# Per-head output sums for the later token blocks: the PSUM layout of the head matmuls and the evacuation by ScalarE and VectorE

A Trainium2 kernel in raw Bass, reviewed for correctness before it was run.

## The reference

~~~python
import numpy as np
import jax
import jax.numpy as jnp
def _softmax(x, axis=-1):
    return jax.nn.softmax(x, axis=axis)
def _gelu(x):
    return jax.nn.gelu(x, approximate=True)
def _silu(x):
    return jax.nn.silu(x)
def _sigmoid(x):
    return jax.nn.sigmoid(x)
def _layernorm(x, axis=-1, eps=1e-05):
    m = jnp.mean(x, axis=axis, keepdims=True)
    v = jnp.var(x, axis=axis, keepdims=True)
    return (x - m) / jnp.sqrt(v + eps)
def _scatter_add(tgt, idx, src, axis=0):
    return tgt.at[idx].add(src)
def _segment_sum(src, seg, n):
    return jax.ops.segment_sum(src, seg, n)
kernel_name = 'mk_lm_tower_d1_tok_ids2048_r4_e46c6d'
def setup_inputs(seed: int=0):
    np.random.seed(seed)
    _w = jnp.asarray
    def _rec_inputs():
        import jax
        import jax.numpy as jnp
        _rk = jax.random.key(seed)
        x = jax.random.randint(jax.random.fold_in(_rk, 1), (16, 256), 0, 128, jnp.int32)
        return x
    x = _rec_inputs()
    def _L0_tok_setup():
        import jax, jax.numpy as jnp
        import numpy as np
        VOCAB = 128
        D_VIS = 512
        D_TXT = 512
        EPS = 1e-06
        VOCAB_OFFSET = 0
        def rms_norm(x, weight, eps):
            xf = x.astype(jnp.float32)
            var = jnp.mean(xf * xf, axis=-1, keepdims=True)
            normed = xf * jax.lax.rsqrt(var + eps)
            if weight is not None:
                normed = normed * weight.astype(jnp.float32)
            return normed.astype(x.dtype)
        key = jax.random.key(seed)
        k_ids, k_emb, k_w, k_proj = jax.random.split(key, 4)
        input_ids = jax.random.randint(k_ids, (8, 1024), 0, VOCAB, dtype=jnp.int64)
        emb_table = jax.random.normal(k_emb, (VOCAB, D_VIS), dtype=jnp.float32) * 0.02
        norm_weight = jnp.ones((D_VIS,), dtype=jnp.float32) + 0.01 * jax.random.normal(k_w, (D_VIS,), dtype=jnp.float32)
        proj_weight = jax.random.normal(k_proj, (D_TXT, D_VIS), dtype=jnp.float32) * 0.02
        return {'input_ids': input_ids, 'emb_table': emb_table, 'norm_weight': norm_weight, 'proj_weight': proj_weight}
    _L0_tok_all = _L0_tok_setup()
    _L0_tok_in = {k: v for k, v in _L0_tok_all.items() if k in ('emb_table', 'norm_weight', 'proj_weight')}
    del _L0_tok_all
    def _L0_attn_setup():
        import jax, jax.numpy as jnp
        import numpy as np
        B, T, HID = (1, 512, 512)
        H = 16
        D = HID // H
        EPS = 1e-05
        def _layer_norm(x, eps=1e-05):
            mu = jnp.mean(x, axis=-1, keepdims=True)
            var = jnp.mean((x - mu) ** 2, axis=-1, keepdims=True)
            return (x - mu) * jax.lax.rsqrt(var + eps)
        def _feature_map(x, gamma, beta):
            return _layer_norm(x * gamma + beta)
        key = jax.random.key(seed)
        ks = jax.random.split(key, 8)
        s = HID ** (-0.5)
        return {'hidden_states': jax.random.normal(ks[0], (B, T, HID), jnp.float32), 'Wq': jax.random.normal(ks[1], (HID, HID), jnp.float32) * s, 'Wk': jax.random.normal(ks[2], (HID, HID), jnp.float32) * s, 'Wv': jax.random.normal(ks[3], (HID, HID), jnp.float32) * s, 'Wo': jax.random.normal(ks[4], (HID, HID), jnp.float32) * s, 'gamma': 1.0 + 0.1 * jax.random.normal(ks[5], (D,), jnp.float32), 'beta': 0.1 * jax.random.normal(ks[6], (D,), jnp.float32)}
    _L0_attn_all = _L0_attn_setup()
    _L0_attn_in = {k: v for k, v in _L0_attn_all.items() if k in ('Wq', 'Wk', 'Wv', 'Wo', 'gamma', 'beta')}
    del _L0_attn_all
    def _L0_ffn_setup():
        import jax, jax.numpy as jnp
        import numpy as np
        HIDDEN = 512
        INTER = 2048
        SCALE = 64.0
        def fwht(x):
            orig_shape = x.shape
            n = orig_shape[-1]
            x = x.reshape(-1, n)
            h = 1
            while h < n:
                x = x.reshape(-1, n // (2 * h), 2, h)
                a, b = (x[:, :, 0, :], x[:, :, 1, :])
                x = jnp.stack([a + b, a - b], axis=2).reshape(-1, n)
                h *= 2
            return (x / jnp.sqrt(jnp.asarray(n, x.dtype))).reshape(orig_shape)
        key = jax.random.key(seed)
        ks = jax.random.split(key, 8)
        inp = jax.random.normal(ks[0], (4, 512, HIDDEN), dtype=jnp.float32)
        SU_ug = jnp.where(jax.random.bernoulli(ks[1], 0.5, (HIDDEN,)), 1.0, -1.0).astype(jnp.float32)
        SU_dp = jnp.where(jax.random.bernoulli(ks[2], 0.5, (INTER,)), 1.0, -1.0).astype(jnp.float32)
        Wscale_ug = jax.random.uniform(ks[3], (2 * INTER,), jnp.float32, 0.5, 1.5)
        Wscale_dp = jax.random.uniform(ks[4], (HIDDEN,), jnp.float32, 0.5, 1.5)
        W_up = jax.random.normal(ks[5], (INTER, HIDDEN), dtype=jnp.float32) * 0.02
        W_gate = jax.random.normal(ks[6], (INTER, HIDDEN), dtype=jnp.float32) * 0.02
        W_down = jax.random.normal(ks[7], (HIDDEN, INTER), dtype=jnp.float32) * 0.02
        return {'input': inp, 'SU_ug': SU_ug, 'SU_dp': SU_dp, 'Wscale_ug': Wscale_ug, 'Wscale_dp': Wscale_dp, 'W_up': W_up, 'W_gate': W_gate, 'W_down': W_down}
    _L0_ffn_all = _L0_ffn_setup()
    _L0_ffn_in = {k: v for k, v in _L0_ffn_all.items() if k in ('SU_ug', 'SU_dp', 'Wscale_ug', 'Wscale_dp', 'W_up', 'W_gate', 'W_down')}
    del _L0_ffn_all
    return {'x': x, 'L0_tok_emb_table': _L0_tok_in['emb_table'], 'L0_tok_norm_weight': _L0_tok_in['norm_weight'], 'L0_tok_proj_weight': _L0_tok_in['proj_weight'], 'L0_attn_Wq': _L0_attn_in['Wq'], 'L0_attn_Wk': _L0_attn_in['Wk'], 'L0_attn_Wv': _L0_attn_in['Wv'], 'L0_attn_Wo': _L0_attn_in['Wo'], 'L0_attn_gamma': _L0_attn_in['gamma'], 'L0_attn_beta': _L0_attn_in['beta'], 'L0_ffn_SU_ug': _L0_ffn_in['SU_ug'], 'L0_ffn_SU_dp': _L0_ffn_in['SU_dp'], 'L0_ffn_Wscale_ug': _L0_ffn_in['Wscale_ug'], 'L0_ffn_Wscale_dp': _L0_ffn_in['Wscale_dp'], 'L0_ffn_W_up': _L0_ffn_in['W_up'], 'L0_ffn_W_gate': _L0_ffn_in['W_gate'], 'L0_ffn_W_down': _L0_ffn_in['W_down']}
def reference(x, L0_tok_emb_table, L0_tok_norm_weight, L0_tok_proj_weight, L0_attn_Wq, L0_attn_Wk, L0_attn_Wv, L0_attn_Wo, L0_attn_gamma, L0_attn_beta, L0_ffn_SU_ug, L0_ffn_SU_dp, L0_ffn_Wscale_ug, L0_ffn_Wscale_dp, L0_ffn_W_up, L0_ffn_W_gate, L0_ffn_W_down):
    import jax
    import jax.numpy as jnp
    def _L0_tok_ref(input_ids, emb_table, norm_weight, proj_weight):
        import jax, jax.numpy as jnp
        import numpy as np
        VOCAB = 128
        D_VIS = 512
        D_TXT = 512
        EPS = 1e-06
        VOCAB_OFFSET = 0
        def rms_norm(x, weight, eps):
            xf = x.astype(jnp.float32)
            var = jnp.mean(xf * xf, axis=-1, keepdims=True)
            normed = xf * jax.lax.rsqrt(var + eps)
            if weight is not None:
                normed = normed * weight.astype(jnp.float32)
            return normed.astype(x.dtype)
        hard_emb = emb_table[input_ids - VOCAB_OFFSET]
        hard_emb_norm = rms_norm(hard_emb, norm_weight, EPS)
        proj = jnp.einsum('bsd,ed->bse', hard_emb_norm, proj_weight)
        return rms_norm(proj, None, EPS)
    def _L0_attn_ref(hidden_states, Wq, Wk, Wv, Wo, gamma, beta):
        import jax, jax.numpy as jnp
        import numpy as np
        B, T, HID = (1, 512, 512)
        H = 16
        D = HID // H
        EPS = 1e-05
        def _layer_norm(x, eps=1e-05):
            mu = jnp.mean(x, axis=-1, keepdims=True)
            var = jnp.mean((x - mu) ** 2, axis=-1, keepdims=True)
            return (x - mu) * jax.lax.rsqrt(var + eps)
        def _feature_map(x, gamma, beta):
            return _layer_norm(x * gamma + beta)
        b, t, _ = hidden_states.shape
        q = (hidden_states @ Wq.T).reshape(b, t, H, D)
        k = (hidden_states @ Wk.T).reshape(b, t, H, D)
        v = (hidden_states @ Wv.T).reshape(b, t, H, D)
        q = _feature_map(q, gamma, beta)
        k = _feature_map(k, gamma, beta)
        q = q * D ** (-0.5)
        attn = jnp.einsum('bqhd,bkhd->bhqk', q, k) ** 2
        mask = jnp.tril(jnp.ones((t, t), dtype=bool))
        attn = jnp.where(mask, attn, 0.0)
        o = jnp.einsum('bhqk,bkhd->bqhd', attn, v)
        z = jnp.sum(attn, axis=-1)
        o = o / (jnp.swapaxes(z, 1, 2)[..., None] + EPS)
        o = o.reshape(b, t, H * D)
        return o @ Wo.T
    def _L0_ffn_ref(input, SU_ug, SU_dp, Wscale_ug, Wscale_dp, W_up, W_gate, W_down):
        import jax, jax.numpy as jnp
        import numpy as np
        HIDDEN = 512
        INTER = 2048
        SCALE = 64.0
        def fwht(x):
            orig_shape = x.shape
            n = orig_shape[-1]
            x = x.reshape(-1, n)
            h = 1
            while h < n:
                x = x.reshape(-1, n // (2 * h), 2, h)
                a, b = (x[:, :, 0, :], x[:, :, 1, :])
                x = jnp.stack([a + b, a - b], axis=2).reshape(-1, n)
                h *= 2
            return (x / jnp.sqrt(jnp.asarray(n, x.dtype))).reshape(orig_shape)
        n = SU_ug.shape[0]
        x = input.reshape(-1, n)
        x = fwht(x * SU_ug) / SCALE
        x_up = x @ W_up.T * (Wscale_ug[:INTER] * SCALE)
        x_gate = x @ W_gate.T * (Wscale_ug[INTER:] * SCALE)
        x = jax.nn.silu(x_gate) * x_up
        x = fwht(x * SU_dp) / SCALE
        x = x @ W_down.T * (Wscale_dp * SCALE)
        return x.reshape(input.shape)
    h = _L0_tok_ref(x, L0_tok_emb_table, L0_tok_norm_weight, L0_tok_proj_weight)
    h = h + _L0_attn_ref(_layernorm(h, axis=-1), L0_attn_Wq, L0_attn_Wk, L0_attn_Wv, L0_attn_Wo, L0_attn_gamma, L0_attn_beta)
    h = h + _L0_ffn_ref(_layernorm(h, axis=-1), L0_ffn_SU_ug, L0_ffn_SU_dp, L0_ffn_Wscale_ug, L0_ffn_Wscale_dp, L0_ffn_W_up, L0_ffn_W_gate, L0_ffn_W_down)
    return h
_drawn_inputs = setup_inputs
def setup_inputs(seed=0):
    import zlib
    import numpy as np
    out = dict(_drawn_inputs(seed))
    spreads = {}
    factors = {}
    for name, (base, spread) in spreads.items():
        noise = np.random.default_rng([zlib.crc32(name.encode()), seed]).standard_normal(out[name].shape)
        drawn = base * np.exp(spread * noise) if base else spread * noise
        out[name] = jnp.asarray(drawn.astype(out[name].dtype))
    for name, factor in factors.items():
        out[name] = (out[name] * factor).astype(out[name].dtype)
    return out
~~~

## The kernel before

This version passed the check below.

Parts that the change does not touch are left out, as marked.

~~~python
from contextlib import ExitStack
import concourse.bass as bass
from concourse import mybir
ALU = mybir.AluOpType
ACT = mybir.ActivationFunctionType
AX = mybir.AxisListType
F32 = mybir.dt.float32
F16 = mybir.dt.float16
I32 = mybir.dt.int32
U32 = mybir.dt.uint32
P = 128
SLOTS = 32
W_TOP = 2.0 ** 12
V_TOP = 2.0 ** 10
A_TOP = 2.0 ** 10
TINY = 1e-30
EXPONENT = 0x7F800000
RING = 3
TURNED = 12
UNIT_AT = tuple(range(1, 13))
UNITS_BESIDE = 10
SQUARES_AT = {j: (3, j) for j in range(4)} | {8 + j: (4 + j // 4, j % 4) for j in range(8)}
WO_SQUARES_AT = (4, 5, 6, 7)
WO_UNIT_AT = (13, 14, 15, 16)
DOWN_SQUARES = (4, 3, 3, 2, 2, 2)
BOUND_BESIDE, FIT_BESIDE = 1, 6
MIXED_BEFORE = 4
MIX_BESIDE = (1, 2, 3, 3, 4, 5, 5, 6, 7, 7, 9, 10)
SPLIT_BESIDE = (9, 10, 10, 11, 11, 12, 12, 13, 13, 14, 14, 15, 15, 16, 16, 17)
HADA_BESIDE = (11, 12, 13, 14, 15, 16, 16, 17, 17, 18, 18, 19, 19, 20, 21, 22)
DOWN_ORDER = (3, 2, 0, 1)
SUMS_AT = (4, 8, 12, 15)
ROWS_AT = (17, 19, 21, 23)
WO_AT = (18, 20, 22, 24)
X_LOW_AT = (20, 22, 24, 26)
X_MIX_AT = (23, 25, 27, 29)
FETCH_AT = {0: ((1, 0), (1, 1)), 1: ((1, 2), (1, 3)), 3: ((2, 0), (2, 1)), 4: ((2, 2), (2, 3)),
            7: ((3, 0), (3, 1)), 8: ((3, 2), (3, 3))}
NEXT_AT = (12, 14, 18, 25)
# ... lines 40 to 54 left out
def fetched(n, q, m):
    if q == 0:
        return 0, 4 * (n - 2) + m
    return 1 + m, 3 * (n - 2) + q - 1
def by_matmul(n):
    return isinstance(n, int) and n < 2
def first(n):
    return isinstance(n, int) and n == 0
def tower(nc, x, emb, norm_w, proj_w, wq, wk, wv, wo, gamma, beta, su_ug, su_dp, wsc_ug, wsc_dp,
          w_up, w_gate, w_down, c_square, c_half, c_column, out):
    VOCAB, D = emb.shape
    BATCH, SEQ = x.shape
    DH = gamma.shape[0]
    H = D // DH
    INTER = w_up.shape[0]
    DC = D // P
    FT = INTER // P
    T = 512
    NB = BATCH * SEQ // T
    QUADS = H // 4
    GROUPS = 2 * INTER // 512
    UNITS = GROUPS * DC
    D_UNITS = FT
    PARAMS = 8 * 16
# ... lines 79 to 87 left out
    with ctx:
        def sb(name, shape, dt=F32):
            return ctx.enter_context(nc.sbuf_tensor(name, shape, dt))
        def sem(name):
            return ctx.enter_context(nc.semaphore(name))
        h_table = nc.dram_tensor("h_table", [VOCAB, D], F32, kind="Internal").ap()
        att_tables = [nc.dram_tensor(f"att_table{q}", [VOCAB, 8 * P], F16, kind="Internal").ap() for q in range(QUADS)]
# ... lines 95 to 119 left out
        PB = [p_even, p16]
# ... lines 121 to 149 left out
        HID = [words(hid[:, i // 2, 8 * (i % 2):8 * (i % 2) + 8, :].rearrange("p a b -> p (a b)")) for i in range(4)]
        GU = [words(wgu[:, n, :, :, :, :].rearrange("p a b c d -> p (a b c d)")) for n in range(GROUPS)]
        WD = [words(wd[:, i, :, :, :, :].rearrange("p q a b c -> p (q a b c)")) for i in range(DC)]
        OT, XT = [words(t[:, :, :, :].rearrange("p a b c -> p (a b c)")) for t in (oT, xT)]
        P16 = words(p16[:, :, :, :].rearrange("p a b c -> p (a b c)"))
        H1A, late = [h1[:, i, :, :].rearrange("p a b -> p (a b)") for i in range(2)]
        small_raw = [v.rearrange("p (a b) -> p a b", a=4) for v in (XT, P16, H1A, HID[2], HID[3])]
        small_t = [v.rearrange("p (a b) -> p a b", a=4) for v in (OT, WD[0], WD[1], OT)]
        emb_s, embn, nw_b, h_tok = [HID[0][:, 512 * i:512 * i + 512] for i in range(4)]
        x1, xTf, qk = HID[1][:, 0:512], HID[1][:, 512:1024], HID[1][:, 1024:2048]
        qk2, ones = XT[:, 0:1024], late[:, 1664:1792]
        qkT = H1A[:, 0:1024]
        sq = HID[0].rearrange("p (a b) -> p a b", a=4)
        raw = [v.rearrange("p (i d) -> p i d", i=4) for v in GU]
        gb, stat = cnt[:, 0:64], cnt[:, 64:192]
        prm = wide[0:52, 0:128]
        stage = [late[:, 512 * i:512 * i + 512].bitcast(F16).rearrange("p (l d) -> p l d", l=2) for i in range(RING)]
        v_diag = late[:, 1024:1536].rearrange("p (a b) -> p a b", a=4)
        unit_diag = [late[:, 128 * i:128 * i + 128] for i in range(4)]
        p16_odd = hid[:, 0, 0:8, :].rearrange("p (l j) t -> p l j t", l=2)
        ident, hada = late[:, 1536:1664], late[:, 1664:1792]
        ss, rn, rnp, inv = [late[:, 1792 + 32 * i:1824 + 32 * i] for i in range(4)]
        eb, eb2, ssd, st4, red, ssw = [late[:, 1920 + 16 * i:1936 + 16 * i] for i in range(6)]
        banks = [ctx.enter_context(nc.psum_tensor(f"bank{i}", [P, 512], F32)) for i in range(8)]
        GATE, UP = banks[0:2], banks[2:4]
        Y = banks[0:4]
        PICK = banks[4:6]
        COUNT = banks[7]
        HEADS = [banks[6 + i][:, 0:8 * (DH + 1)].rearrange("p (i d) -> p i d", d=DH + 1) for i in range(2)]
        WOUT = banks[6:8]
        UP0 = [banks[2 + s % 2 if s < 10 else 2] for s in range(FT)]
        D_HADA = [banks[3] if HADA_BESIDE[v] < FT else banks[4 + v % 2] for v in range(16)]
        COUNT0 = banks[2]
        SUMS = banks[3]
        BOUND = [banks[3][:, 0:1], banks[7][:, 500:501], banks[7][:, 501:502]]
        TURN_SMALL = [banks[4], banks[5], banks[0], banks[1]] * 3 + [banks[0], banks[3]] * 2
        TURN = banks[0:3]
        VT, PROJ, QKV, QK_TURN, SCORE = banks[6], banks[7], [banks[7], banks[6], banks[1]], banks[4:6], banks[4:8]
        names = """c_land e_land nw_land p_land w_land0 w_land1 w_land2 w_land3 par_land h_stored
        gu_land0 gu_land1 gu_land2 gu_land3 gu_land4 gu_land5 gu_land6 gu_land7 d_land0 d_land1 d_land2 d_land3
        ids_land idc_land hrow_land stored
        dve_step pool_step
        emb_ss emb_n t_ready t_copied vt_ready vt_copied proj_ready tok_ready x1_ready qk_ready v_ready
        prm_ready prm_copied hada16_ready
        feat_ready score_ready a_sq a_hi a_lo v_hi v_lo wo_hi wo_lo wo_scale wo_sum
        wv_sq wv_ss wv_diag wo_sq pow_asked pow_given qk_turned qk_copied
        gu_ss gu_rn gu_pow gu_scaled turned st_diag st_scaled st_hi st_lo st_low turn_land0 turn_land1 turn_land2
        d_ss d_mix sc_ready bound_asked bound_sum bound_low bound_pow bound_done split_scaled
        d_hada d_hi d_lo oT_land xn_land
        tab_stored idp_land pg_land0 pg_land1 pg_land2 pg_land3 pg_land4 pt_land0 pt_land1 pt_land2 pt_land3 pt_land4 ps_done
        onehotT_ready onehot_ready count_ready count_copied picked p_done ph_done pl_done
        heads_ready den_done rden_done o_done oh_done ol_done o_flipped oT_done
        wo_ready h1_done bn_done mv_done ve_done rstd_done xs_done xa_done xm_done xh_done xl_done
        flip_ready xc_done xhada_ready xThi_done xT_done
        gate_ready up_ready silu_done a_done ah_done al_done y_ready y_done y_last_done""".split()
        S = {n: sem(n) for n in names}
        def column(n):
            return 4 * (n // 2) + FT * (n % 2)
        def unit_place(u):
            return 2 * (u // 8) + u % 2, u // 2 % 4
        def unit_raw(x):
            if x < UNITS:
                n, i = unit_place(x)
                return raw[n][:, i, :]
            v = x - UNITS
            return WD[DOWN_ORDER[v % 4]][:, 512 * (v // 4):512 * (v // 4) + 512]
        def unit_scale(x):
            if x < UNITS:
                n, i = unit_place(x)
                return rn[:, column(n) + i:column(n) + i + 1]
            dt = DOWN_ORDER[(x - UNITS) % 4]
            return wsd_s[:, dt:dt + 1]
        def unit_home(x):
            if x < UNITS:
                n, i = unit_place(x)
                return wgu[:, n, i, :, :, :].rearrange("p l k f -> p (l k) f")
            v = x - UNITS
            return wd[:, DOWN_ORDER[v % 4], v // 4, :, :, :].rearrange("p l f d -> p (l f) d")
        def turning(x):
# ... lines 229 to 244 left out
        def _(sp):
# ... lines 246 to 260 left out
            small_load(1)
            nc.sync.dma_start(ids_b[:, :], x_rows[0:1, :].broadcast_to([P, T])).then_inc(S["ids_land"], 16)
            nc.sync.dma_start(ids_c[:, :], x_cols[0, :, :]).then_inc(S["idc_land"], 16)
            small_load(2)
# ... lines 265 to 275 left out
            def load_ids_rows(n):
                sp.wait_ge(S["c_land"], 16)
                sp.wait_ge(S["onehotT_ready"], n)
                nc.sync.dma_start(ids_b[:, :], x_rows[n:n + 1, :].broadcast_to([P, T])).then_inc(S["ids_land"], 16)
            def store_tables():
                sp.wait_ge(S["a_lo"], 4)
# ... lines 282 to 287 left out
            def p_turn(n, q, m):
# ... lines 289 to 293 left out
                if n == 2 and q == 1 and m == 0:
                    sp.wait_ge(S["heads_ready"], 2 * QUADS)
                elif m == 0 and (n, q) != (2, 0):
                    sp.wait_ge(S["heads_ready"], QUADS * n + q - 1)
                nc.sync.dma_start_transpose(PB[q % 2][:, :, :, m * P:(m + 1) * P].rearrange("p l j t -> p (l j) t"),
                                            stages[way]).then_inc(S[f"pt_land{way}"], 16)
# ... lines 300 to 310 left out
            def o_turn(n, q):
                if q == 0:
                    sp.wait_ge(S["wo_ready"], 4 * n)
                sp.wait_ge(S["ol_done"], QUADS * n + q + 1)
                nc.sync.dma_start_transpose(oT[:, q, :, :].rearrange("p l (m t) -> p (l m) t", t=P),
                                            o16.rearrange("p l d -> p (l d)")).then_inc(S["oT_land"], 16)
            def x_turn(n, m):
                sp.wait_ge(S["xl_done"], 4 * n + m + 1)
                sp.wait_ge(S["xhada_ready"], 4 * n + m)
                nc.sync.dma_start_transpose(xn16.rearrange("p (k t) -> p k t", t=P),
# ... lines 321 to 381 left out
        def _(pool):
# ... lines 383 to 448 left out
            def head_low(n, q):
                pool.wait_ge(S["oh_done"], QUADS * n + q + 1)
                nc.gpsimd.tensor_tensor(o16[:, 1, :], wide[:, :], o16[:, 0, :], ALU.subtract)\
                    .then_inc(S["ol_done"], 1)
# ... lines 453 to 517 left out
        def _(dve):
# ... lines 519 to 530 left out
            def pair_norm(g):
                dve.wait_ge(S["gu_ss"], 8 * g + 8)
                nc.vector.tensor_scalar(pair_columns(ss, g), pair_columns(ss, g), TINY, None, ALU.max).then_inc(S["gu_rn"], 1)
            def pair_scale(g):
                dve.wait_ge(S["gu_pow"], g + 1)
# ... lines 536 to 539 left out
            def unit_diagonal(x):
# ... lines 541 to 543 left out
                dve.wait_ge(S["gu_scaled"], x // 8 + 1)
                nc.vector.tensor_scalar(unit_diag[x % 4], ident, unit_scale(x), None, ALU.mult).then_inc(S["st_diag"], 1)
            def unit_low(x):
                dve.wait_ge(S["st_hi"], x + 1)
# ... lines 548 to 606 left out
            def fit_scale():
# ... lines 608 to 612 left out
                link(nc.vector.reciprocal(gl[:, 15:16], gl[:, 12:13]))
                nc.vector.tensor_scalar(k_d, gl[:, 15:16], 2.0 ** -24 / INTER ** 0.5, None, ALU.mult).then_inc(S["bound_done"], 1)
            def ids(n):
                if by_matmul(n):
# ... lines 617 to 627 left out
                if by_matmul(n):
                    dve.wait_ge(S["heads_ready"], QUADS * n)
                for c in range(4):
                    last = nc.vector.tensor_scalar((onehot0 if by_matmul(n) else onehot)[:, c, :], iota_row, ids_f[:, c:c + 1], None, ALU.is_equal)
# ... lines 632 to 636 left out
            nc.vector.memset(val[:, 0, :, DH:DH + 1], 1.0)
            nc.vector.memset(val[:, 1, :, DH:DH + 1], 0.0).then_inc(S["v_lo"], 1)
            dve.wait_ge(S["emb_ss"], 1)
            nc.vector.tensor_scalar(stat[:, 0:1], stat[:, 10:11], 1.0 / D, 1e-6, ALU.mult, ALU.add).then_inc(S["pow_asked"], 1)
            dve.wait_ge(S["nw_land"], 16)
            dve.wait_ge(S["pow_given"], 1)
# ... lines 643 to 645 left out
            dve.wait_ge(S["emb_ss"], 2)
            nc.vector.tensor_scalar(stat[:, 2:3], stat[:, 11:12], 1.0 / D, 1e-6, ALU.mult, ALU.add).then_inc(S["pow_asked"], 1)
            dve.wait_ge(S["pow_given"], 2)
            nc.vector.tensor_scalar(h_tok, PROJ[:, :], stat[:, 3:4], None, ALU.mult).then_inc(S["tok_ready"], 1)
            dve.wait_ge(S["tok_ready"], 1)
            link(nc.vector.bn_stats(bn[:, :], h_tok))
            link(nc.vector.bn_aggr(mv[:, :], bn[:, :]))
            nc.vector.tensor_scalar(stat[:, 4:5], mv[:, 1:2], 1e-5, None, ALU.add).then_inc(S["pow_asked"], 1)
            dve.wait_ge(S["pow_given"], 3)
            nc.vector.tensor_scalar(x1, h_tok, mv[:, 0:1], stat[:, 5:6], ALU.subtract, ALU.mult).then_inc(S["x1_ready"], 1)
            dve.wait_ge(S["t_ready"], 8)
            ids(0)
            dve.wait_ge(S["wv_sq"], 4)
            nc.vector.tensor_scalar(vn[:, 0:4], vn[:, 12:16], TINY, None, ALU.max).then_inc(S["wv_ss"], 1)
            def heads(v, n=H):
                return v.rearrange("p (h d) -> p h d", d=DH)
# ... lines 662 to 665 left out
            def features(i):
# ... lines 667 to 675 left out
                link(nc.vector.reduce_sum(var, heads(b), AX.X))
                nc.vector.tensor_scalar(var, var, 1.0 / DH, 1e-5, ALU.mult, ALU.add).then_inc(S["pow_asked"], 1)
            def features_scaled(i):
                dve.wait_ge(S["pow_given"], 4 + i)
# ... lines 680 to 712 left out
            def wo_fit():
# ... lines 714 to 716 left out
                link(nc.vector.reciprocal(gl[:, 4:5], gl[:, 2:3]))
                nc.vector.tensor_scalar(k_o, gl[:, 4:5], 2.0 ** -15 / V_TOP, None, ALU.mult).then_inc(S["wo_scale"], 1)
            def wo_low(k):
                dve.wait_ge(S["wo_hi"], k + 1)
                nc.vector.scalar_tensor_tensor(wo_t[:, 1, k, :], TURN[(TURNED + k) % 3][:, :], vn[:, k:k + 1], wo_t[:, 0, k, :],
                                               ALU.mult, ALU.subtract).then_inc(S["wo_lo"], 1)
            def product(n, s):
                if s < H:
                    i = H * n + s
                    if by_matmul(n):
                        dve.wait_ge(S["picked"], i + 1)
                        if s == 0:
                            dve.wait_ge(S["count_copied"], n + 1)
                        if i >= 2:
                            dve.wait_ge(S["pl_done"], i - 1)
                        nc.vector.tensor_tensor(prod[:, s % 2, :], PICK[s % 2][:, :], cnt[:, :], ALU.mult)\
                            .then_inc(S["p_done"], 1)
                    else:
                        halves_of = p_pair(n, s)
                        if s % 4 == 0:
                            for m in range(4) if s else (3,):
                                way, g = fetched(n, s // 4, m)
                                dve.wait_ge(S[f"pt_land{way}"], 16 * g + 16)
                        if s == 1:
                            dve.wait_ge(S["xhada_ready"], 4 * n)
                        dve.wait_ge(S["pl_done"], i - 1)
                        nc.vector.tensor_tensor(prod[:, s % 2, :], halves_of[:, 0, s % 4, :], halves_of[:, 1, s % 4, :], ALU.add)\
                            .then_inc(S["ps_done"], 1)
                        if s == 0:
                            dve.wait_ge(S["count_copied"], n + 1)
                        dve.wait_ge(S["ps_done"], i - 2 * H + 1)
                        nc.vector.tensor_tensor(prod[:, s % 2, :], prod[:, s % 2, :], cnt[:, :], ALU.mult)\
                            .then_inc(S["p_done"], 1)
            def head_rows(n, q):
                i = QUADS * n + q
                dve.wait_ge(S["heads_ready"], i + 1)
                for k in range(2):
                    z = HEADS[k][:, :, DH:DH + 1].rearrange("p (m h) a -> p m (h a)", m=2)
                    last = nc.vector.tensor_tensor(zr[:, 2 * k:2 * k + 2, :], z,
                                                   eps_col.rearrange("p (m a) -> p m a", a=1).broadcast_to([P, 2, 4]),
                                                   ALU.add)
                last.then_inc(S["den_done"], 1)
                dve.wait_ge(S["den_done"], i + 1)
                nc.vector.reciprocal(zr[:, :, :], zr[:, :, :]).then_inc(S["rden_done"], 1)
                dve.wait_ge(S["rden_done"], i + 1)
                dve.wait_ge(S["ol_done"], i)
                for k in range(2):
                    last = nc.vector.tensor_tensor(
                        wide[:, 256 * k:256 * k + 256].rearrange("p (i d) -> p i d", d=DH), HEADS[k][:, :, 0:DH],
                        zr[:, 2 * k:2 * k + 2, :].rearrange("p m (h a) -> p (m h) a", a=1).broadcast_to([P, 8, DH]),
                        ALU.mult)
                last.then_inc(S["o_done"], 1)
            def x_low(n, m):
                dve.wait_ge(S["xh_done"], 4 * n + m + 1)
                nc.vector.scalar_tensor_tensor(x16[:, 1, :], wide[:, :], rstd[:, m:m + 1], x16[:, 0, :],
                                               ALU.mult, ALU.subtract).then_inc(S["xl_done"], 1)
            def xT_low(n, m):
                dve.wait_ge(S["xThi_done"], 4 * n + m + 1)
                c = slice(m * P, (m + 1) * P)
                nc.vector.tensor_tensor(xT[:, 1, :, c], PICK[1][:, :].rearrange("p (k t) -> p k t", t=P), xT[:, 0, :, c],
                                        ALU.subtract).then_inc(S["xT_done"], 1)
            def row_of(n, m):
# ... lines 779 to 793 left out
            def row_norm(n, m):
# ... lines 795 to 799 left out
                dve.wait_ge(S["mv_done"], i + 1)
                nc.vector.tensor_scalar(ve[:, m:m + 1], mv[:, 1:2], 1e-5, None, ALU.add).then_inc(S["ve_done"], 1)
                dve.wait_ge(S["xl_done"], i)
                dve.wait_ge(S["ol_done"], QUADS * n + QUADS)
                nc.vector.scalar_tensor_tensor(wide[:, :], row, mv[:, 0:1], su_b[:, :], ALU.subtract, ALU.mult)\
                    .then_inc(S["xs_done"], 1)
                dve.wait_ge(S["xs_done"], i + 1)
                butterfly(halves(x_mid, P), halves(wide[:, :], P)).then_inc(S["xa_done"], 1)
                dve.wait_ge(S["xa_done"], i + 1)
                butterfly(halves(wide[:, :], 2 * P), halves(x_mid, 2 * P)).then_inc(S["xm_done"], 1)
            def attend(n, s):
                if s in SUMS_AT and not by_matmul(n):
# ... lines 812 to 854 left out
            def finish(b, m):
# ... lines 856 to 859 left out
                nc.vector.scalar_tensor_tensor(o_out[m][:, :], Y[m][:, :], k_d,
                                               h1[:, bass.ds(b % 2, 1), m, :].rearrange("p a d -> p (a d)"),
                                               ALU.mult, ALU.add).then_inc(S["y_done" if m < 3 else "y_last_done"], 1)
            att_low(0)
            att_low(1)
# ... lines 865 to 943 left out
        def _(act):
            squares = {}
            def square_sum(dst, src, name, unused=sg[:, :], **kw):
# ... lines 947 to 951 left out
                nc.scalar.activation(out, src, ACT.Square, accum_out=dst, **kw).then_inc(S[name], 1)
            def copy(dst, src, **kw):
                return nc.scalar.activation(dst, src, ACT.Copy, **kw)
            def gu_square(n, i):
# ... lines 956 to 969 left out
            def unit_high(x):
                if x < TURNED:
                    n, i = unit_place(x)
                    act.wait_ge(S["turned"], x + 1)
                    copy(wgu[:, n, i, 0, :, :].rearrange("p k f -> p (k f)"), TURN[x % 3][:, :]).then_inc(S["st_hi"], 1)
                    return
                if x >= TURNED + RING:
# ... lines 977 to 979 left out
                if x < UNITS:
                    act.wait_ge(S["gu_scaled"], x // 8 + 1)
                    copy(unit_raw(x), unit_raw(x), scale=unit_scale(x)).then_inc(S["st_scaled"], 1)
                    act.wait_ge(S["st_scaled"], x - TURNED + 1)
                    copy(stage_of(x)[:, 0, :], unit_raw(x)).then_inc(S["st_hi"], 1)
                else:
                    act.wait_ge(S["d_mix"], 4 * min(x - UNITS, 3) + 4)
                    act.wait_ge(S["split_scaled"], 1)
                    copy(stage_of(x)[:, 0, :], unit_raw(x), scale=unit_scale(x)).then_inc(S["st_hi"], 1)
            for dst, src in ((c16[:, :], c_half), (ccol[:, :], c_column), (gb[:, 0:DH], rows(gamma, DH)),
                             (gb[:, DH:2 * DH], rows(beta, DH)), (prm[0:16, :], in_rows(su_dp)),
# ... lines 991 to 995 left out
            def small_copy(u):
                act.wait_ge(S["t_ready"], u + 1)
                copy(small_t[u // 4][:, u % 4, :], TURN_SMALL[u][:, :]).then_inc(S["t_copied"], 1)
            act.wait_ge(S["vt_ready"], 1)
            copy(xTf, VT[:, :]).then_inc(S["vt_copied"], 1)
            for u in range(4):
                small_copy(u)
# ... lines 1003 to 1008 left out
            act.wait_ge(S["vt_ready"], 2)
            copy(xTf, VT[:, :]).then_inc(S["vt_copied"], 1)
            act.wait_ge(S["w_land2"], 16)
            for rt in range(DC):
# ... lines 1013 to 1016 left out
            def qk_copy(i):
                act.wait_ge(S["qk_turned"], i + 1)
                copy(qkT[:, 512 * i:512 * i + 512], QK_TURN[i][:, :]).then_inc(S["qk_copied"], 1)
            for u in range(12, 16):
                small_copy(u)
# ... lines 1022 to 1025 left out
            act.wait_ge(S["count_ready"], 1)
            copy(cnt[:, :], COUNT0[:, :]).then_inc(S["count_copied"], 1)
            qk_copy(1)
            act.wait_ge(S["h_stored"], 16)
            act.wait_ge(S["score_ready"], 1)
            att_v = att[:, :, :, :].rearrange("p l (q j) v -> p l j q v", j=4)
            for j in range(4):
                nc.scalar.activation(sq[:, j, :], SCORE[j][:, :], ACT.Square).then_inc(S["a_sq"], 1)
                act.wait_ge(S["a_sq"], j + 1)
                copy(att_v[:, 0, j, :, :], sq[:, j, :].rearrange("p (q v) -> p q v", v=P), scale=32.0).then_inc(S["a_hi"], 1)
            def val_high():
                act.wait_ge(S["v_ready"], 1)
                copy(val[:, 0, :, 0:DH], QKV[2][:, :].rearrange("p (h d) -> p h d", d=DH), scale=V_TOP).then_inc(S["v_hi"], 1)
            def wo_high(k):
                if k == 0:
                    act.wait_ge(S["wo_scale"], 4)
                act.wait_ge(S["t_ready"], 17 + k)
                copy(wo_t[:, 0, k, :], TURN[(TURNED + k) % 3][:, :], scale=vn[:, k:k + 1]).then_inc(S["wo_hi"], 1)
            def product(n, s):
                if s == 0 and not first(n):
                    act.wait_ge(S["count_ready"], n + 1)
                    act.wait_ge(S["p_done"], H * n)
                    copy(cnt[:, :], COUNT[:, :]).then_inc(S["count_copied"], 1)
                if s < H:
                    i = H * n + s
                    act.wait_ge(S["p_done"], i + 1)
                    if s % 4 == 0 and isinstance(n, int) and n == 1:
                        act.wait_ge(S["heads_ready"], QUADS * n + s // 4)
                    if s % 4 == 0 and s >= 8 and first(n):
                        act.wait_ge(S["heads_ready"], s // 4 - 1)
                    copy(p_pair(n, s)[:, 0, s % 4, :], prod[:, s % 2, :]).then_inc(S["ph_done"], 1)
            def head_high(n, q):
                act.wait_ge(S["o_done"], QUADS * n + q + 1)
                if not first(n) and not (isinstance(n, int) and q == 0):
                    act.wait_ge(S["oT_land"], 16 * (QUADS * (n - 1) + q))
                copy(o16[:, 0, :], wide[:, :]).then_inc(S["oh_done"], 1)
            def xT_high(n, m):
                act.wait_ge(S["xhada_ready"], 4 * n + m + 1)
                if m == 0:
                    act.wait_ge(S["up_ready"], FT * n)
                copy(xT[:, 0, :, m * P:(m + 1) * P], PICK[1][:, :].rearrange("p (k t) -> p k t", t=P))\
                    .then_inc(S["xThi_done"], 1)
            def x_high(n, m):
                act.wait_ge(S["xm_done"], 4 * n + m + 1)
                act.wait_ge(S["rstd_done"], 4 * n + m + 1)
                if first(n):
                    act.wait_ge(S["flip_ready"], m)
                elif not (isinstance(n, int) and m == 0):
                    act.wait_ge(S["xn_land"], 16 * (4 * (n - 1) + m))
                copy(x16[:, 0, :], wide[:, :], scale=rstd[:, m:m + 1]).then_inc(S["xh_done"], 1)
            def attend(n, s):
                if s - 1 in WO_AT:
                    x_high(n, WO_AT.index(s - 1))
                if s in SUMS_AT and not by_matmul(n):
                    head_high(n, SUMS_AT.index(s))
                if s in X_MIX_AT:
                    xT_high(n, X_MIX_AT.index(s))
            def attend_first(s):
                if s in O_AT0:
                    head_high(0, O_AT0.index(s))
                if s in O_FLIP_AT0:
                    q = O_FLIP_AT0.index(s)
                    act.wait_ge(S["o_flipped"], q + 1)
                    copy(oT[:, q, :, :], banks[6][:, :].bitcast(F16).rearrange("p (l t) -> p l t", l=2))\
                        .then_inc(S["oT_done"], 1)
            def x_copied(m):
                act.wait_ge(S["flip_ready"], m + 1)
                act.wait_ge(S["xhada_ready"], m)
                copy(xn16, PICK[0][:, :].bitcast(F16)).then_inc(S["xc_done"], 1)
            def tail():
                for m in range(4):
# ... lines 1097 to 1117 left out
            def feed_high(b, s):
                if s < FT:
# ... lines 1120 to 1122 left out
                    act.wait_ge(S["a_done"], FT * b + s + 1)
                    copy(hid[:, 0, s, :], a32[:, :]).then_inc(S["ah_done"], 1)
            for s in range(SLOTS0):
                product(0, s)
# ... lines 1127 to 1175 left out
        def _(pe):
# ... lines 1177 to 1203 left out
            def bound_sum(i):
                pe.wait_ge(S["bound_asked"], i + 1)
                mm(BOUND[i], ones, st4[:, 8 + i:9 + i], start=True, stop=True).then_inc(S["bound_sum"], 1)
            def down_hada(v):
                if v and (HADA_BESIDE[v] < FT or v % 2 == 0 and HADA_BESIDE[v - 2] < FT):
# ... lines 1209 to 1215 left out
                mm(D_HADA[v][:, :], hada16[:, :], w[:, 0, :], start=True, stop=False)
                mm(D_HADA[v][:, :], hada16[:, :], w[:, 1, :], start=False, stop=True).then_inc(S["d_hada"], 1)
            pe.wait_ge(S["c_land"], 16)
            def small_unit(u):
# ... lines 1220 to 1286 left out
            def wo_sum():
                pe.wait_ge(S["prm_copied"], 1)
                pe.wait_ge(S["wo_scale"], 1)
                mm(SUMS[:, 0:2], ones, st4[:, 4:6], start=True, stop=True).then_inc(S["wo_sum"], 1)
            def attend(n, s):
                if s == 0 and not first(n):
                    pe.wait_ge(S["onehot_ready"], 2 * n + 2)
                    pe.wait_ge(S["h1_done"], 4 * n)
                    count(n, COUNT)
                for h in () if not by_matmul(n) else (0, 1) if s == 0 else (s + 1,) if s + 1 < H else ():
                    i = H * n + h
                    if h == 0:
                        pe.wait_ge(S["onehotT_ready"], n + 1)
                    if first(n) and h < 4:
                        pe.wait_ge(S["a_lo"], h + 1)
                    if h < 2 and not first(n):
                        pe.wait_ge(S["xT_done"], 4 * n)
                    if i >= 2:
                        pe.wait_ge(S["p_done"], i - 1)
                    mm(PICK[h % 2][:, :], att[:, 0, h, :], onehotT[:, :], start=True, stop=False)
                    mm(PICK[h % 2][:, :], att[:, 1, h, :], onehotT[:, :], start=False, stop=True).then_inc(S["picked"], 1)
                heads_at, wo_at, mix_at = (HEADS_AT0, (), ()) if first(n) else (SUMS_AT, WO_AT, X_MIX_AT)
                if s in heads_at:
                    q = heads_at.index(s)
                    pe.wait_ge(S["pl_done"], H * n + 4 * q + 4)
                    if first(n):
                        pe.wait_ge(S["oT_done"], q)
                    if not (first(n) and q == 0):
                        pe.wait_ge(S["o_done"], QUADS * n + q)
                    if q == 0:
                        pe.wait_ge(S["count_copied"], n + 1)
                    if first(n) and q == 0:
                        pe.wait_ge(S["a_sq"], 4)
                        pe.wait_ge(S["v_lo"], 2)
                    weights = p_pair(n, 4 * q)
                    for m in range(4):
                        for j in range(4):
                            for w, p in ((0, 0), (1, 0), (0, 1)):
                                begin = m % 2 == 0 and j == 0 and w == 0 and p == 0
                                final = m % 2 == 1 and j == 3 and p == 1
                                last = mm(HEADS[m // 2][:, 4 * (m % 2) + j, :], weights[:, p, j, m * P:(m + 1) * P],
                                          val[:, w, 4 * q + j, :], start=begin, stop=final, skip_group_check=True)
                    last.then_inc(S["heads_ready"], 1)
                if first(n) and s in O_FLIP_AT0:
                    q = O_FLIP_AT0.index(s)
                    pe.wait_ge(S["ol_done"], QUADS * n + q + 1)
                    bank = banks[6][:, :].bitcast(F16)
                    for l in range(2):
                        for m in range(4):
                            c = (4 * l + m) * P
                            last = nc.tensor.transpose(bank[:, c:c + P], o16[:, l, m * P:(m + 1) * P], ident16)
                    last.then_inc(S["o_flipped"], 1)
                if s in mix_at:
                    x_mix(n, mix_at.index(s))
                if s in wo_at:
                    wo_rows(n, wo_at.index(s))
            def x_flip(m):
                pe.wait_ge(S["xl_done"], m + 1)
                pe.wait_ge(S["xc_done"], m)
                bank = PICK[0][:, :].bitcast(F16)
                for i in range(2):
                    for k in range(DC):
                        c = (DC * i + k) * P
                        last = nc.tensor.transpose(bank[:, c:c + P], x16[:, i, k * P:(k + 1) * P], ident16)
                last.then_inc(S["flip_ready"], 1)
            def x_mix(n, m):
# ... lines 1353 to 1361 left out
                mm(PICK[1][:, :], hada16[:, :], xn16[:, 0:512], start=True, stop=False)
                mm(PICK[1][:, :], hada16[:, :], xn16[:, 512:1024], start=False, stop=True).then_inc(S["xhada_ready"], 1)
            def wo_rows(n, m):
                if m == 0 and first(n):
                    pe.wait_ge(S["oT_done"], QUADS)
                    pe.wait_ge(S["wo_lo"], 4)
                elif m == 0:
                    pe.wait_ge(S["oT_land"], 16 * QUADS * n)
                if m >= 2:
                    pe.wait_ge(S["h1_done"], 4 * n + m - 1)
# ... lines 1372 to 1387 left out
            def feed_half(s, half, bank, done):
# ... lines 1389 to 1392 left out
                last.then_inc(done, 1)
            def down_rows(b, m, part):
                c = slice(m * P, m * P + P)
                for f in range(4 * part, 4 * part + 4):
# ... lines 1397 to 1400 left out
            def feed_down(b, s):
                m, part = (s - FT) // 4, (s - FT) % 4
                if m == 0:
                    pe.wait_ge(S["al_done"], FT * b + 4 * part + 4)
                    if part == 0:
                        pe.wait_ge(S["silu_done"], FT * b + FT - 1)
# ... lines 1407 to 1410 left out
            def feed_down_by_parts(s):
                part, m = (s - FT) // 4, (s - FT) % 4
                if m == 0:
                    pe.wait_ge(S["al_done"], 4 * part + 4)
                    pe.wait_ge(S["d_lo"], 4 * part + 4)
                if part == 0:
                    pe.wait_ge(*((S["silu_done"], FT - 1 + m) if m < 2 else (S["a_done"], FT) if m == 2 else (S["d_lo"], 5)))
# ... lines 1418 to 1445 left out
            for s in range(SLOTS):
                now = down_hadas(s)
                if s < FT:
# ... lines 1449 to 1460 left out
                    if s == FIT_BESIDE + 1:
                        pe.wait_ge(S["o_done"], QUADS + 1)
                        bound_sum(2)
                    pe.wait_ge(*landed(2 * s + 1))
# ... lines 1465 to 1482 left out
_INS = ["x", "L0_tok_emb_table", "L0_tok_norm_weight", "L0_tok_proj_weight", "L0_attn_Wq", "L0_attn_Wk", "L0_attn_Wv",
        "L0_attn_Wo", "L0_attn_gamma", "L0_attn_beta", "L0_ffn_SU_ug", "L0_ffn_SU_dp", "L0_ffn_Wscale_ug",
        "L0_ffn_Wscale_dp", "L0_ffn_W_up", "L0_ffn_W_gate", "L0_ffn_W_down"]
def constants(seq):
# ... lines 1487 to 1494 left out
    half = np.concatenate([ident, causal[:P], causal[P:, P:], np.tile(np.arange(P), (P, 1))], axis=1)
# ... lines 1496 to 1498 left out
def kernel(**inputs):
# ... lines 1500 to 1507 left out
    for name, a in given.items():
        arrays[f"in_{name}"] = a
        args.append(nc.dram_tensor(f"in_{name}", a.shape, mybir.dt.from_np(a.dtype), kind="ExternalInput").ap())
    shape = (batch, seq, given["L0_tok_emb_table"].shape[1])
    out = nc.dram_tensor("out", shape, F32, kind="ExternalOutput").ap()
# ... lines 1513 to 1515 left out
~~~

## The change

For blocks `n >= 2`, the PICK banks are free while heads are summed, so the head products spread over four banks, one per 128-row chunk. The high and low halves of `val` become one 66-column moving operand, so each head and row chunk needs two matmuls instead of three. ScalarE copies the low-value product into `wide` while VectorE adds epsilon to the denominators and inverts them. VectorE then adds the high part and normalises all 16 rows-of-heads in one multiply.

~~~diff
--- before.py
+++ after.py
@@ -175,8 +175,9 @@
         Y = banks[0:4]
         PICK = banks[4:6]
         COUNT = banks[7]
         HEADS = [banks[6 + i][:, 0:8 * (DH + 1)].rearrange("p (i d) -> p i d", d=DH + 1) for i in range(2)]
+        WIDE_HEADS = [banks[4 + m][:, 0:8 * (DH + 1)].rearrange("p (j l d) -> p j l d", j=4, l=2) for m in range(4)]
         WOUT = banks[6:8]
         UP0 = [banks[2 + s % 2 if s < 10 else 2] for s in range(FT)]
         D_HADA = [banks[3] if HADA_BESIDE[v] < FT else banks[4 + v % 2] for v in range(16)]
         COUNT0 = banks[2]
@@ -197,9 +198,9 @@
         d_ss d_mix sc_ready bound_asked bound_sum bound_low bound_pow bound_done split_scaled
         d_hada d_hi d_lo oT_land xn_land
         tab_stored idp_land pg_land0 pg_land1 pg_land2 pg_land3 pg_land4 pt_land0 pt_land1 pt_land2 pt_land3 pt_land4 ps_done
         onehotT_ready onehot_ready count_ready count_copied picked p_done ph_done pl_done
-        heads_ready den_done rden_done o_done oh_done ol_done o_flipped oT_done
+        heads_ready den_done rden_done vl_copied o_summed o_done oh_done ol_done o_flipped oT_done
         wo_ready h1_done bn_done mv_done ve_done rstd_done xs_done xa_done xm_done xh_done xl_done
         flip_ready xc_done xhada_ready xThi_done xT_done
         gate_ready up_ready silu_done a_done ah_done al_done y_ready y_done y_last_done""".split()
         S = {n: sem(n) for n in names}
@@ -746,9 +747,32 @@
                             dve.wait_ge(S["count_copied"], n + 1)
                         dve.wait_ge(S["ps_done"], i - 2 * H + 1)
                         nc.vector.tensor_tensor(prod[:, s % 2, :], prod[:, s % 2, :], cnt[:, :], ALU.mult)\
                             .then_inc(S["p_done"], 1)
+            def wide_head_rows(n, q):
+                i = QUADS * n + q
+                dve.wait_ge(S["heads_ready"], i + 1)
+                for m in range(4):
+                    z = WIDE_HEADS[m][:, :, 0, DH:DH + 1].rearrange("p h a -> p (h a)")
+                    last = nc.vector.tensor_scalar(zr[:, m, :], z, eps_col[:, m % 2:m % 2 + 1], None, ALU.add)
+                last.then_inc(S["den_done"], 1)
+                dve.wait_ge(S["den_done"], i + 1)
+                nc.vector.reciprocal(zr[:, :, :], zr[:, :, :]).then_inc(S["rden_done"], 1)
+                dve.wait_ge(S["vl_copied"], i - 2 * QUADS + 1)
+                for m in range(4):
+                    part = wide[:, 128 * m:128 * m + 128].rearrange("p (j d) -> p j d", d=DH)
+                    last = nc.vector.tensor_tensor(part, WIDE_HEADS[m][:, :, 0, 0:DH], part, ALU.add)
+                last.then_inc(S["o_summed"], 1)
+                dve.wait_ge(S["rden_done"], i + 1)
+                dve.wait_ge(S["o_summed"], i - 2 * QUADS + 1)
+                rows_of_heads = wide[:, :].rearrange("p (i d) -> p i d", d=DH)
+                nc.vector.tensor_tensor(rows_of_heads, rows_of_heads,
+                                        zr[:, :, :].rearrange("p m (h a) -> p (m h) a", a=1).broadcast_to([P, 16, DH]),
+                                        ALU.mult).then_inc(S["o_done"], 1)
             def head_rows(n, q):
+                if not by_matmul(n):
+                    wide_head_rows(n, q)
+                    return
                 i = QUADS * n + q
                 dve.wait_ge(S["heads_ready"], i + 1)
                 for k in range(2):
                     z = HEADS[k][:, :, DH:DH + 1].rearrange("p (m h) a -> p m (h a)", m=2)
@@ -1054,8 +1078,17 @@
                     if s % 4 == 0 and s >= 8 and first(n):
                         act.wait_ge(S["heads_ready"], s // 4 - 1)
                     copy(p_pair(n, s)[:, 0, s % 4, :], prod[:, s % 2, :]).then_inc(S["ph_done"], 1)
             def head_high(n, q):
+                if not by_matmul(n):
+                    act.wait_ge(S["heads_ready"], QUADS * n + q + 1)
+                    act.wait_ge(S["ol_done"], QUADS * n + q)
+                    if q == 0:
+                        act.wait_ge(S["xl_done"], 4 * n)
+                    for m in range(4):
+                        last = copy(wide[:, 128 * m:128 * m + 128].rearrange("p (j d) -> p j d", d=DH),
+                                    WIDE_HEADS[m][:, :, 1, 0:DH])
+                    last.then_inc(S["vl_copied"], 1)
                 act.wait_ge(S["o_done"], QUADS * n + q + 1)
                 if not first(n) and not (isinstance(n, int) and q == 0):
                     act.wait_ge(S["oT_land"], 16 * (QUADS * (n - 1) + q))
                 copy(o16[:, 0, :], wide[:, :]).then_inc(S["oh_done"], 1)
@@ -1318,9 +1351,16 @@
                     if first(n) and q == 0:
                         pe.wait_ge(S["a_sq"], 4)
                         pe.wait_ge(S["v_lo"], 2)
                     weights = p_pair(n, 4 * q)
-                    for m in range(4):
+                    for m in range(4) if not by_matmul(n) else ():
+                        for j in range(4):
+                            both = val[:, :, 4 * q + j, :]
+                            mm(WIDE_HEADS[m][:, j, :, :], weights[:, 0, j, m * P:(m + 1) * P], both, start=j == 0, stop=False,
+                               skip_group_check=True)
+                            last = mm(WIDE_HEADS[m][:, j, 0, :], weights[:, 1, j, m * P:(m + 1) * P], both[:, 0, :],
+                                      start=False, stop=j == 3, skip_group_check=True)
+                    for m in range(4) if by_matmul(n) else ():
                         for j in range(4):
                             for w, p in ((0, 0), (1, 0), (0, 1)):
                                 begin = m % 2 == 0 and j == 0 and w == 0 and p == 0
                                 final = m % 2 == 1 and j == 3 and p == 1
~~~

## The check

The check is the build for the chip, then a run in the instruction-level simulator with its race detector on. The run must end, and the outputs must be finite and agree with the reference within bounds. The ways it can end:

A. it passes
B. a data race: two accesses to the same memory (SBUF, PSUM or DRAM) that nothing orders, a PSUM bank conflict among them
C. a semaphore race: a wait that different increments can meet, or an increment or clear that is not ordered with a wait and can change what the wait sees
D. deadlock or hang: instructions wait on each other for ever, whether the build finds the cycle, the simulator stops, or the run times out
E. NaN or inf turns up in an output or on the way
F. wrong values: finite, but they differ from the reference by more than the check allows
G. a read of memory that was never written or still holds another tile's data, or an access out of bounds
H. the build refuses the kernel: no space, an operand or instruction that the hardware rules do not allow, or a check of the builder such as low-precision accumulation
I. the chip stops the program with an error

## The review, before the run

**PSUM layout and written-bits: safe.** `WIDE_HEADS[m]` takes 4·2·33 = 264 fp32 columns, 1056 bytes, inside one bank. `start=j == 0` clears the bank's bits once. The j = 1..3 `both` matmuls then find clear bits and overwrite. Each `weights[:, 1, ...]` matmul adds onto columns its own `both` matmul just set. Slot l=0 holds hi·hi + hi·lo and slot l=1 holds lo·hi, the same three terms as before. `val[:, 1, :, DH]` is 0.0, so the denominator lies wholly in l=0.

**Indices: safe.** The old offset, 256·(m//2) + 32·(4·(m%2)+j), equals the new 128m + 32j. `zr[:, m, :]` and `eps_col[:, m % 2]` match the old `[P, 2, 4]` broadcast. The VectorE add takes one PSUM input and one SBUF input.

**Reuse of banks 4–7 by PE.**
- Bank 7 (COUNT): `count_copied >= n + 1` at q = 0.
- Banks 6 and 7 (WOUT): `h1_done >= 4 * n` at slot 0.
- Bank 5 (`x_mix` of n-1): the block's first feed matmul must wait for all of `xT`. That wait is not shown, but PE passes it before slot 4.
- Bank 4: the last picks of n=1 end through `p_done` and `pl_done`. `D_HADA` ends before the last part of the down products.
- Between q's: `o_done >= QUADS * n + q`, and `o_done` follows `vl_copied`, so both readers are finished.
- Later `wo_rows` and `x_mix` sit behind `oT_land`, hence behind `o_done`.

**`wide`: safe.** ScalarE is now its first writer. It waits for `ol_done >= QUADS * n + q` (Pool has read the previous head) and, at q = 0, `xl_done >= 4 * n` (the last `x_low` of n-1). VectorE waits for `vl_copied`, then `o_summed`, before rewriting in place. ScalarE reads again after `o_done`.

**Counts: safe.** `vl_copied` and `o_summed` start at n = 2 and step once per q. With i = 4n+q the waits are i-8+1: 1 at n=2, q=0 and 24 at n=7, q=3. `den_done` and `rden_done` still step once per q for every n.

**Deadlock: a doubt.** VectorE now waits on ScalarE inside the slot. Slot 15 needs the slot-15 product before its sums, so both engines must already run `product` before `attend`. The relative order of feed and attend is not visible. If ScalarE ran `feed_high` first and VectorE ran attend first, `a_done` and `vl_copied` would wait on each other. Using the same order on both engines is more likely.

**Least trusted: ScalarE and VectorE on the same banks after `heads_ready`.** Both engines are released by the same count, i+1.
- VectorE at once runs four `tensor_scalar(zr[:, m, :], z, ...)`, reading column DH of banks 4, 5, 6, 7.
- ScalarE at once runs four `copy(wide[...], WIDE_HEADS[m][:, :, 1, 0:DH])`, reading banks 4, 5, 6, 7 in the same order over all 128 partitions.
- ScalarE waits for no `den_done`. VectorE waits for `vl_copied` only after the reciprocal.

So the denominator reads and the low-part copies are unordered on the same bank and quadrants, in all 24 executions. Only the later high-part adds are ordered.

The columns differ and both are reads, so no bytes conflict. However, the Trainium skill's PSUM page says any two of the three engines on one bank and quadrant collide. It includes ScalarE reads against VectorE reads at disjoint columns, and advises guarding by bank. The older visible code keeps to this: `wo_low` waits for `wo_hi`, `xT_low` waits for `xThi_done`, and `bound_sum(2)` waits for `o_done` before touching bank 7 beside HEADS. The new path drops the rule. What stays open is whether the detector counts a read against a read.

**Numerics.** fp32 sums of the same terms in a slightly different order; no new range risk.

Chances: A 0.35, B 0.44, C 0.01, D 0.12, E 0.01, F 0.03, G 0.01, H 0.02, I 0.01.

Forecast: B

## The result

The version failed with a data race.

~~~text
PsumBankConflict: PSUM bank conflict (core 0): Activation READ(bank4) and the earlier DVE READ(bank4) both use PSUM bank 4, partitions 0-31, and nothing orders them: the earlier instruction is DVE instruction #411 and engine Activation is only synchronized with DVE instructions through #410. Two engines may not access one 2048-byte PSUM bank within the same 32-partition quadrant at the same time, reads included and whether or not their bytes overlap (here partitions 0-127 on DVE and 0-127 on Activation): the bank is one single-ported RAM per partition and the hardware does not arbitrate. On trn2 the NEFF runs to completion and NRT reports TRAINIUM_NC_ERROR_TYPE_PSUM_COLLISION (NRT_EXEC_COMPLETED_WITH_ERR, code 1004), a colliding read can return corrupted data and a colliding Activation or DVE write is mostly dropped; measured for every pairing of a PE write, an Activation read or write and a DVE read or write in one block, clean across quadrants and across banks. Order the two with a semaphore wait, or put them on different banks. (neuron-cc's scheduler fences such pairs, in a pass concourse does not run; Tile serializes the accesses to each PSUM bank.)
Prior Instruction I-3110 : DVE TensorScalarPtr wait:S[heads_ready]>=R[DVE_tmp_3107] out=[dt.float32@zr_set:[[16, 128], [1, 4]]] in=[dt.float32@bank4_set+32:[[512, 128], [66, 4]], dt.float32@ccol_set:[[3, 128], [1, 1]]] op0=AluOpType.add reverse0=False op1=AluOpType.bypass reverse1=False apply_transpose=False is_tensor_scalar_addr=False is_scalar_tensor_tensor=False is_tensor_tensor_scan=False negate_second_output=False 
Current Instruction I-4355 : ACT Activation wait:S[xl_done]>=R[Activation_tmp_4348] out=[dt.float32@wide_set:[[512, 128], [1, 128]]] in=[dt.float32@bank4_set+33:[[512, 128], [66, 4], [1, 32]], 0, 1, 0] func=ActivationFunctionType.Copy 
~~~

## The repair

A later version passed the same check. Against the failing version:

~~~diff
--- before.py
+++ after.py
@@ -744,26 +744,25 @@
                         nc.vector.tensor_tensor(prod[:, s % 2, :], halves_of[:, 0, s % 4, :], halves_of[:, 1, s % 4, :], ALU.add)\
                             .then_inc(S["ps_done"], 1)
                         if s == 0:
                             dve.wait_ge(S["count_copied"], n + 1)
                         dve.wait_ge(S["ps_done"], i - 2 * H + 1)
                         nc.vector.tensor_tensor(prod[:, s % 2, :], prod[:, s % 2, :], cnt[:, :], ALU.mult)\
                             .then_inc(S["p_done"], 1)
             def wide_head_rows(n, q):
                 i = QUADS * n + q
-                dve.wait_ge(S["heads_ready"], i + 1)
+                dve.wait_ge(S["vl_copied"], i - 2 * QUADS + 1)
                 for m in range(4):
                     z = WIDE_HEADS[m][:, :, 0, DH:DH + 1].rearrange("p h a -> p (h a)")
                     last = nc.vector.tensor_scalar(zr[:, m, :], z, eps_col[:, m % 2:m % 2 + 1], None, ALU.add)
                 last.then_inc(S["den_done"], 1)
                 dve.wait_ge(S["den_done"], i + 1)
                 nc.vector.reciprocal(zr[:, :, :], zr[:, :, :]).then_inc(S["rden_done"], 1)
-                dve.wait_ge(S["vl_copied"], i - 2 * QUADS + 1)
                 for m in range(4):
                     part = wide[:, 128 * m:128 * m + 128].rearrange("p (j d) -> p j d", d=DH)
                     last = nc.vector.tensor_tensor(part, WIDE_HEADS[m][:, :, 0, 0:DH], part, ALU.add)
                 last.then_inc(S["o_summed"], 1)
                 dve.wait_ge(S["rden_done"], i + 1)
                 dve.wait_ge(S["o_summed"], i - 2 * QUADS + 1)
                 rows_of_heads = wide[:, :].rearrange("p (i d) -> p i d", d=DH)
                 nc.vector.tensor_tensor(rows_of_heads, rows_of_heads,
                                         zr[:, :, :].rearrange("p m (h a) -> p (m h) a", a=1).broadcast_to([P, 16, DH]),
~~~

## Which parts matter

Each of these was run through the same check:

- only the part of the repair at lines 753 to 753 (from `dve.wait_ge(S["heads_ready"], i + 1)`) of the failing version: passed the check
- only the part of the repair at lines 760 to 760 (from `dve.wait_ge(S["vl_copied"], i - 2 * QUADS + 1)`) of the failing version: failed with a data race, as before

## Why

For blocks with `not by_matmul(n)`, the change gives each `WIDE_HEADS[m]` bank two readers, and both are released by the same increment from PE.

- **VectorE.** `wide_head_rows` waits on `dve.wait_ge(S["heads_ready"], i + 1)`. It then reads the denominator column of banks 4 to 7 in `nc.vector.tensor_scalar(zr[:, m, :], z, eps_col[:, m % 2:m % 2 + 1], None, ALU.add)`.
- **ScalarE.** `head_high` waits on `act.wait_ge(S["heads_ready"], QUADS * n + q + 1)`, which is the same count. It then copies `WIDE_HEADS[m][:, :, 1, 0:DH]` out of the same four banks, in the same order.

ScalarE's other waits, `ol_done` and, at q = 0, `xl_done`, concern the reuse of `wide`. Neither is raised by the denominator reads. VectorE's wait on `vl_copied` stood after the reciprocal, so of that q's VectorE reads from these banks it ordered only the later high-part adds. Before the change only VectorE read these sums, so `heads_ready` alone was enough.

The message matches this line by line. The DVE instruction is a `TensorScalarPtr` waiting on `heads_ready`. It reads `bank4_set+32` with step 66 and count 4: column DH = 32 of slot l = 0 for four heads, so m = 0. The Activation reads `bank4_set+33` as [66, 4], [1, 32]: slot l = 1, columns 0 to 31, again m = 0. Its wait is on `xl_done`, which `head_high` issues only when `q == 0`. Both cover partitions 0-127. Activation knows of DVE work "through #410", and the denominator read is #411, so nothing orders the pair. The bytes are disjoint and both accesses are reads, but the rule goes by bank and quadrant, "reads included".

The repair makes `dve.wait_ge(S["vl_copied"], i - 2 * QUADS + 1)` the first wait of `wide_head_rows`. `vl_copied` is raised by ScalarE's last copy of that q: 1 at n = 2, q = 0, and 24 at n = 7, q = 3. For that q, VectorE therefore reads none of the four banks until ScalarE has finished with all of them. The old `heads_ready` wait becomes unnecessary, because ScalarE itself waited for that count before copying. The next trip is closed too: PE's next head sums wait for `o_done`, which follows VectorE's last PSUM read, and ScalarE's next copies wait for `heads_ready`.

The runs of parts decide which line matters. Replacing the wait at line 753 alone passed. Deleting the lower wait at line 760 alone failed as before, so that deletion is only the removal of a wait that the moved one had made redundant. The line 753 edit is a cure: it adds a real order between the two engines. Its cost is that the denominators no longer overlap the ScalarE copies.

The message does not print which n the reported trip belongs to, since the waits are register-held. It does not show which source line is DVE #410. Whether ordering the other way (ScalarE waiting for `den_done` before its copies) would also pass is not run.

## On a chip

It could do harm on a chip: the tool message, like the Trainium skill's page "PSUM — Partial Sum Buffer", says that overlapping ScalarE and VectorE reads of one bank and quadrant raise a collision error (code 1004) and can return corrupted data. Here that could spoil the denominators or the low parts. No chip run is shown, so how often the two short streams would overlap in time is not known.

## The review in hindsight

The review was right on both the letter and the place. The deciding step was to compare the release conditions of the two readers: "Both engines are released by the same count, i+1", with "ScalarE waits for no `den_done`. VectorE waits for `vl_copied` only after the reciprocal." It also set aside the fact that the columns differ, because the PSUM rule goes by bank and quadrant.

One flaw is the remaining hedge, "What stays open is whether the detector counts a read against a read", with 0.35 left on passing. The PSUM page it cited lists ScalarE reads against VectorE reads as measured collisions, and the failure class includes bank conflicts. Once the missing order was shown, there was less doubt than that.

The deadlock doubt, a mutual wait of `a_done` and `vl_copied`, did not come true: the repaired version makes VectorE wait for `vl_copied` even earlier and passes.

## What to carry to other kernels

When a change adds a second engine that reads a PSUM result, list every access by both engines between the producer's increment and the bank's next use, and require an order for each pair on one bank and quadrant. Two unordered reads by different engines still conflict there, even of disjoint columns. A wait placed before the second access to a bank does nothing for an earlier access to the same bank, so put the handoff wait before the first one. Before dropping the separate wait for the producer, check that the other engine waits for the same count from the producer ahead of the instruction that raises the handoff.
